# A change to a kernel

A Trainium2 kernel in Tile for eight cores. Each change is traced through the code before it is run; then its result is given, and at the end why.

## The inputs

From the reference program:

~~~python
kernel_name = 'mk_xattn_ffn_d1_seqx_r4_51124d'
~~~

The reference program's inputs, by name, type and shape, before any split over the cores:

~~~text
x: bfloat16 [2, 1024, 256]
ctx_1024: bfloat16 [2, 77, 256]
L0_xattn_Wq: bfloat16 [256, 256]
L0_xattn_Wkv: bfloat16 [32, 256]
L0_xattn_Wc: bfloat16 [256, 256]
L0_ffn_w1: bfloat16 [8, 1024, 256]
L0_ffn_w2: bfloat16 [8, 256, 512]
L0_ffn_router_w: bfloat16 [8, 256]
~~~

## The kernel

This version passes the check below. Lines that stand in the diff are not repeated here, as marked.

~~~python
# ... lines 1 to 5 stand in the diff
ACTF = mybir.ActivationFunctionType
AX = mybir.AxisListType
ENG = mybir.EngineType
NK = 77
C = 96
HB = [(0, 6), (6, 6), (12, 4)]
def input_shard_spec():
    return {
        "x": ("core_a", ("core_b", "hbm"), None),
        "ctx_1024": ("core_a", None, None),
        "L0_ffn_w1": (("core_a", "core_b", "hbm"), None, None),
        "L0_ffn_w2": (("core_a", "core_b", "hbm"), None, None),
    }
def kernel(tc, ins, outs):
    with (
        tc.sbuf_pool(name="sb", bufs=1) as sb,
        tc.psum_pool(name="ps", bufs=3) as ps,
        tc.psum_pool(name="ps2", bufs=4) as ps2,
        tc.psum_pool(name="ps1", bufs=1) as ps1,
        tc.manual_schedule(engines={ENG.PE, ENG.Activation, ENG.DVE, ENG.Pool, ENG.SP}),
    ):
        body(tc, ins, outs, sb, ps, ps2, ps1)
def body(tc, ins, outs, sb, ps, ps2, ps1):
    nc = tc.nc
    x, ctx = ins["x"], ins["ctx_1024"]
    Wq, Wkv, Wc = ins["L0_xattn_Wq"], ins["L0_xattn_Wkv"], ins["L0_xattn_Wc"]
    w1, w2, rw = ins["L0_ffn_w1"], ins["L0_ffn_w2"], ins["L0_ffn_router_w"]
    out = outs[0]
    groups = [list(range(8))]
    PE, ACT, DVE, POOL, SP = nc.tensor, nc.scalar, nc.vector, nc.gpsimd, nc.sync
    def pa(shape, dt=F32):
        return ps.tile(shape, dt, name="pa", tag="pa")
    def pb(shape, dt=F32):
# ... lines 39 to 48 stand in the diff
    SP.dma_start(out=wkv_sb[:], in_=Wkv[:, :])
    w1_sb = tl("w1_sb", [128, 2, 4, 256])
    SP.dma_start(out=w1_sb[:], in_=w1[0].rearrange("(g p n) d -> p g n d", g=2, p=128))
    w2_sb = tl("w2_sb", [128, 2, 512])
    SP.dma_start(out=w2_sb[:], in_=w2[0].rearrange("(k p) i -> p k i", p=128))
    wc_sb = tl("wc_sb", [128, 2, 256])
    SP.dma_start(out=wc_sb[:], in_=Wc[:, :].rearrange("(k p) d -> p k d", p=128))
    rw_sb = tl("rw_sb", [8, 256])
    SP.dma_start(out=rw_sb[:], in_=rw[:, :])
    ones_bf = tl("ones_bf", [128, 128])
    DVE.memset(ones_bf[:], 1.0)
    nones = tl("nones", [128, 1])
    DVE.memset(nones[:], -1.0)
    warm = tl("warm", [128, 1], F32)
    DVE.memset(warm[:], 0.0)
    ACT.activation(warm[:], warm[:], ACTF.Exp)
    nhalf = tl("nhalf", [128, 2], F32)
    DVE.memset(nhalf[:], -0.5)
    ident = tl("ident", [128, 128])
    POOL.affine_select(out=ident[:], in_=ones_bf[:], compare_op=ALU.is_equal, fill=0.0, base=0,
                       pattern=[[-1, 128]], channel_multiplier=1)
    hmask = tl("hmask", [96, 6, NK])
    POOL.affine_select(out=hmask[:], in_=ones_bf[:96, 0:1].unsqueeze(2).broadcast_to([96, 6, NK]),
# ... lines 72 to 111 stand in the diff
        xoT = tl("xoT", [128, 2, 256])
        t = pa([128, 2, 256], BF)
        for i in range(2):
# ... lines 115 to 173 stand in the diff
                               pattern=[[0, 17]], channel_multiplier=cm)
        utri = tl("utri", [128, 128])
        POOL.affine_select(out=utri[:], in_=ones_bf[:], compare_op=ALU.is_gt, fill=0.0, base=0,
                           pattern=[[1, 128]], channel_multiplier=-1)
# ... lines 178 to 308 stand in the diff
                for z in range(2):
                    PE.matmul(m[:, c], wc_sb[:, k, 128 * c:128 * c + 128], rwT[:, k, z],
                              start=k == 0 and z == 0, stop=k == 1 and z == 1)
# ... lines 312 to 317 stand in the diff
        srt = tl("srt", [128, 2, 8], F32)
        msk = tl("msk", [128, 2, 8])
        gs = tl("gs", [128, 2, 8], F32)
        ge = tl("ge", [128, 2, 8], F32)
        gsum = tl("gsum", [128, 2], F32)
        rgs = tl("rgs", [128, 2], F32)
        cw = tl("cw", [128, 2, 8])
        pos = tl("pos", [128, 2, 8])
        oh = tl("oh", [128, 2, 8, C])
        st2 = tl("st2", [128, 2, 6], F32)
        mv2 = tl("mv2", [128, 2, 2], F32)
        ve2 = tl("ve2", [128, 2], F32)
        rs2 = tl("rs2", [128, 2], F32)
        nb2 = tl("nb2", [128, 2], F32)
        def attn_pv(i):
            m = pb([128, 16, 17])
            first = True
            for z, n in ((0, 115), (1, 116)):
                for tr in range(5):
                    c = (4 * z + tr) if tr < 4 else 8 + z
                    if z == 0:
                        PE.matmul(m[:, 3 * tr:3 * tr + 2], pT[:n, i, c], vbd[:n, z], start=first, stop=False)
                        first = False
# ... lines 341 to 347 stand in the diff
            DVE.reciprocal(rd[:], m[:, :, 16:17])
            DVE.tensor_tensor(out=o_sb[:, i], in0=m[:, :, 0:16], in1=rd[:].broadcast_to([128, 16, 16]), op=ALU.mult)
        def attn_t(i):
            t = pb([128, 2, 128], BF)
            for k in range(2):
                PE.transpose(t[:, k, :], o_sb[:, i, 8 * k:8 * k + 8].rearrange("p a b -> p (a b)"), ident[:])
            ACT.copy(oT[:, :, 128 * i:128 * i + 128], t[:])
        def router_mm(i):
            tt = slice(128 * i, 128 * i + 128)
            g = pb([128, 8])
            for k in range(2):
                for z in range(2):
                    PE.matmul(g[:], xoT[:, k, tt], rwT[:, k, z], start=k == 0 and z == 0, stop=False)
            for k in range(2):
                for z in range(2):
# ... lines 363 to 371 stand in the diff
            DVE.tensor_scalar(out=gs[:, i], in0=g[:], scalar1=srt[:, i, 0:1], scalar2=None, op0=ALU.subtract)
        def pos_mm(i):
            p = pb([128, 8])
            if i:
                PE.matmul(p[:], ones_bf[:], msk[:, 0], start=True, stop=False)
# ... lines 377 to 391 stand in the diff
            DVE.tensor_tensor(
                out=oh[:, i, 4 * hf:4 * hf + 4], in0=iota[:, 4 * hf:4 * hf + 4],
                in1=pos[:, i, 4 * hf:4 * hf + 4].unsqueeze(2).broadcast_to([128, 4, C]), op=ALU.is_equal)
        def gates(i):
            ACT.activation(ge[:, i], gs[:, i], ACTF.Exp, scale=rs2[:, i:i + 1], accum_out=gsum[:, i:i + 1])
        def gates_n(i):
            DVE.reciprocal(rgs[:, i:i + 1], gsum[:, i:i + 1])
# ... lines 399 to 433 stand in the diff
        for j in range(4):
            s = pa([128, 2, 2 * C])
            for db in range(2):
# ... lines 437 to 443 stand in the diff
        def gate_up(u):
            q, j = units[u]
            s = pa([128, 2, 2, C])
            for gu in range(2):
                for e in range(2):
                    for k in range(2):
                        c0 = 256 * gu + 128 * k
                        PE.matmul(s[:, gu, e], wall[q][:, 2 * j + e, c0:c0 + 128], xs[:, j, k, C * e:C * e + C],
                                  start=k == 0, stop=k == 1)
            gl = tl("gl", [128, 2, C], bufs=3)
            ACT.activation(gl[:], s[:, 0], ACTF.Silu)
            yy = tl("yy", [128, 2, C], bufs=3)
            DVE.tensor_tensor(out=yy[:], in0=s[:, 1], in1=gl[:], op=ALU.mult)
            ybuf[u] = yy
        def down(u):
            q, j = units[u]
            for e in range(2):
                PE.matmul(yt[j][:, e], ybuf[u][:, e], wall[q][:, 2 * j + e, 512:768],
                          start=q == 0 and e == 0, stop=q == 3 and e == 1)
        cs = tl("cs", [C, 8], F32)
        cwT = tl("cwT", [C, 8, 256])
        def combine_weights():
            m = pa([C, 8])
            for e in range(8):
                for i in range(2):
                    PE.matmul(m[:, e:e + 1], oh[:, i, e], cw[:, i, e:e + 1], start=i == 0, stop=i == 1)
            DVE.tensor_copy(cs[:], m[:])
        def combine_matrix(j):
            t = pa([C, 2, 256], BF)
# ... lines 473 to 508 stand in the diff
~~~

## The check

Each version is built for the chip and then run in the instruction-level simulator with its race detector on. The run must end, and the outputs must be finite and agree with the reference within bounds. A version can fail by a data race, a semaphore race, a deadlock, NaN or inf, wrong values, a read of memory that it has not written, or a refusal by the build. The simulator fills memory that was never written with NaN and refuses most reads of bytes that still belong to an earlier tile. Tile gives a tile its slot at its first write; tiles of one tag take their slots in the order in which the code first writes them, while other ready work may be reordered; a deadlock over slots is found when the kernel is built.

## Change 1, to the kernel above

~~~diff
--- before.py
+++ after.py
@@ -1,5 +1,6 @@
 import concourse.bass as bass
 from concourse import mybir
+from concourse.libnrt import PhysicalAddress, get_dma_mask_from_physical, logical_to_physical_core_id
 BF = mybir.dt.bfloat16
 F32 = mybir.dt.float32
 ALU = mybir.AluOpType
@@ -39,10 +40,10 @@
         return ps2.tile(shape, dt, name="pb", tag="pb")
     def tl(name, shape, dt=BF, **kw):
         return sb.tile(shape, dt, name=name, **kw)
+    wq_sb = tl("wq_sb", [128, 2, 256])
+    SP.dma_start(out=wq_sb[:], in_=Wq[:, :].rearrange("(k p) d -> p k d", p=128))
     ctx_sb = tl("ctx_sb", [NK, 256])
-    SP.dma_start(out=ctx_sb[:], in_=ctx[0])
-    wq_sb = tl("wq_sb", [128, 2, 256])
-    ACT.dma_start(out=wq_sb[:], in_=Wq[:, :].rearrange("(k p) d -> p k d", p=128))
+    ACT.dma_start(out=ctx_sb[:], in_=ctx[0])
     xo_sb = tl("xo_sb", [128, 2, 256])
     SP.dma_start(out=xo_sb[:], in_=x[0].rearrange("(p n) d -> p n d", p=128))
     wkv_sb = tl("wkv_sb", [32, 256])
@@ -72,40 +73,42 @@
                        compare_op=ALU.is_ge, fill=0.0, base=0, pattern=[[-16, 6], [0, NK]], channel_multiplier=1)
     POOL.affine_select(out=hmask[:], in_=hmask[:], compare_op=ALU.is_ge, fill=0.0, base=15,
                        pattern=[[16, 6], [0, NK]], channel_multiplier=-1)
-    kbd = tl("kbd", [102, 6, NK])
-    POOL.affine_select(out=kbd[96:102], in_=nones[96:102].unsqueeze(2).broadcast_to([6, 6, NK]),
-                       compare_op=ALU.is_equal, fill=0.0, base=0, pattern=[[-1, 6], [0, NK]], channel_multiplier=1)
+    kbd = tl("kbd", [103, 6, NK])
+    POOL.affine_select(out=kbd[96:103], in_=nones[96:103].unsqueeze(2).broadcast_to([7, 6, NK]),
+                       compare_op=ALU.is_equal, fill=0.0, base=-1, pattern=[[-1, 6], [0, NK]], channel_multiplier=1)
     kbdf = kbd[:].rearrange("p a b -> p (a b)")
     pid = DVE.partition_id()
-    mst = tl("mst", [128, 2, 3, 102])
+    mst = tl("mst", [128, 2, 3, 104])
     DVE.memset(mst[:], 0.0)
-    qa = tl("qa", [102, 3, 256])
+    DVE.memset(mst[:, :, :, 96:97], 1.0)
+    qa = tl("qa", [103, 3, 256])
     DVE.memset(qa[64:96, 2], 0.0)
+    DVE.memset(qa[96:97, :, 128:256], 1.0)
     rep = tl("rep", [NK, 3, NK])
-    DVE.tensor_copy(rep[:], ident[:NK, :NK].unsqueeze(1).broadcast_to([NK, 3, NK]))
     repf = rep[:].rearrange("p a b -> p (a b)")
+    fill_ps = ps1.tile([128, 512], F32, name="fill", tag="px")
+    def fill(n, cols=512):
+        for _ in range(n):
+            PE.matmul(fill_ps[:, :cols], ones_bf[:], ones_bf[:].unsqueeze(1).broadcast_to([128, 4, 128])
+                      .rearrange("p a b -> p a b")[:, :cols // 128], start=True, stop=True)
     allr = tl("allr", [128, 8, 2, 256])
     wloc = tl("wloc", [NK, 1], F32)
     wall8 = tl("wall8", [NK, 8], F32)
     wp = [tl(f"wp{q}", [128, 6, 128]) for q in range(4)]
     wall = [tl(f"wall{q}", [128, 8, 768]) for q in range(4)]
     with tc.collective(replica_groups=groups, shared_outs=[w[:] for w in wall] + [allr[:], wall8[:]], sems=7) as cc:
+        fill(4)
         t = pa([128, 2, 128], BF)
         for k in range(2):
             PE.transpose(t[:, k, 0:NK], ctx_sb[:, 128 * k:128 * k + 128], ident[:NK, :NK])
         ctxT = tl("ctxT", [128, 2, NK])
-        DVE.tensor_copy(ctxT[:], t[:, :, 0:NK])
+        ACT.copy(ctxT[:], t[:, :, 0:NK])
+        fill(1, 256)
         wqj = tl("wqj", [128, 2, 256])
         wqm = tl("wqm", [128, 2], F32)
-        ACT.activation(wqj[:, 0], wq_sb[:, 0], ACTF.Copy, scale=-1.0 / 256, accum_out=wqm[:, 0:1])
-        DVE.tensor_scalar(out=wqj[:, 1], in0=wq_sb[:, 1], scalar1=-1.0 / 256, scalar2=None, op0=ALU.mult,
-                          op1=ALU.add, accum_out=wqm[:, 1:2])
-        t = pa([128, 2, 256], BF)
-        for db in range(2):
-            for k in range(2):
-                PE.transpose(t[:, db, 128 * k:128 * k + 128], wq_sb[:, k, 128 * db:128 * db + 128], ident[:])
-        wqT = tl("wqT", [128, 2, 256])
-        ACT.copy(wqT[:], t[:])
+        for k in range(2):
+            DVE.tensor_scalar(out=wqj[:, k], in0=wq_sb[:, k], scalar1=-1.0 / 256, scalar2=None, op0=ALU.mult,
+                              op1=ALU.add, accum_out=wqm[:, k:k + 1])
         wqc = tl("wqc", [128, 2, 256])
         for k in range(2):
             DVE.tensor_scalar(out=wqc[:, k], in0=wq_sb[:, k], scalar1=wqm[:, k:k + 1], scalar2=None, op0=ALU.add)
@@ -115,59 +118,62 @@
             for k in range(2):
                 PE.transpose(t[:, k, 128 * i:128 * i + 128], xo_sb[:, i, 128 * k:128 * k + 128], ident[:])
         ACT.copy(xoT[:], t[:])
-        m = pb([128, 2, NK])
-        for db in range(2):
-            for k in range(2):
-                PE.matmul(m[:, db, :], wqc[:, k, 128 * db:128 * db + 128], ctxT[:, k, :], start=k == 0, stop=k == 1)
-        kq = tl("kq", [128, 2, NK])
-        ACT.copy(kq[:], m[:])
         st1 = tl("st1", [128, 2, 6], F32)
         mv1 = tl("mv1", [128, 2, 2], F32)
         ve1 = tl("ve1", [128, 2], F32)
         rs1 = tl("rs1", [128, 2], F32)
+        DVE.bn_stats(out=st1[:, 0], in_=xo_sb[:, 0])
+        m = pb([128, 2, NK])
+        for db in range(2):
+            for k in range(2):
+                PE.matmul(m[:, db, :], wqc[:, k, 128 * db:128 * db + 128], ctxT[:, k, :], start=k == 0, stop=k == 1)
+        kq = tl("kq", [128, 2, NK])
+        DVE.tensor_copy(kq[:], m[:])
+        fill(1, 256)
+        sc = pb([128, 2, NK])
         for i in range(2):
-            DVE.bn_stats(out=st1[:, i], in_=xo_sb[:, i])
+            for k in range(2):
+                PE.matmul(sc[:, i], xoT[:, k, 128 * i:128 * i + 128], kq[:, k, :], start=k == 0, stop=k == 1)
+        smx = tl("smx", [128, 2], F32)
+        eq = tl("eq", [128, 2, NK])
+        ties = tl("ties", [128, 2], F32)
+        rtb = tl("rtb", [128, 2])
+        DVE.bn_stats(out=st1[:, 1], in_=xo_sb[:, 1])
+        DVE.tensor_reduce(out=smx[:], in_=sc[:], axis=AX.X, op=ALU.max)
         for i in range(2):
             DVE.bn_aggr(out=mv1[:, i], in_=st1[:, i])
+        for i in range(2):
+            DVE.tensor_scalar(out=eq[:, i], in0=sc[:, i], scalar1=smx[:, i:i + 1], scalar2=None, op0=ALU.is_equal,
+                              op1=ALU.add, accum_out=ties[:, i:i + 1])
         DVE.tensor_scalar(out=ve1[:].unsqueeze(2), in0=mv1[:, :, 1:2], scalar1=1e-5, scalar2=None, op0=ALU.add)
         POOL.tensor_tensor(out=rs1[:], in0=ve1[:], in1=nhalf[:], op=ALU.pow)
+        with nc.allow_low_precision(reason="reciprocals of small counts"):
+            DVE.reciprocal(rtb[:], ties[:])
         t = pa([128, 2, 32], BF)
         for k in range(2):
             PE.transpose(t[:, k, :], wkv_sb[:, 128 * k:128 * k + 128], ident[:32, :32])
         wkvT = tl("wkvT", [128, 2, 32])
         wkrep = tl("wkrep", [128, 2, 6, 16])
         ACT.copy(wkrep[:], t[:, :, 0:16].unsqueeze(2).broadcast_to([128, 2, 6, 16]))
-        ACT.copy(wkvT[:], t[:])
-        sc = pb([128, 2, NK])
-        for i in range(2):
-            for k in range(2):
-                PE.matmul(sc[:, i], xoT[:, k, 128 * i:128 * i + 128], kq[:, k, :], start=k == 0, stop=k == 1)
-        smx = tl("smx", [128, 2], F32)
-        eq = tl("eq", [128, 2, NK])
-        ties = tl("ties", [128, 2], F32)
-        rtb = tl("rtb", [128, 2])
-        DVE.tensor_reduce(out=smx[:], in_=sc[:], axis=AX.X, op=ALU.max)
-        for i in range(2):
-            DVE.tensor_scalar(out=eq[:, i], in0=sc[:, i], scalar1=smx[:, i:i + 1], scalar2=None, op0=ALU.is_equal,
-                              op1=ALU.add, accum_out=ties[:, i:i + 1])
-        with nc.allow_low_precision(reason="reciprocals of small counts"):
-            DVE.reciprocal(rtb[:], ties[:])
+        t2 = pa([128, 2, 256], BF)
+        for db in range(2):
+            for k in range(2):
+                PE.transpose(t2[:, db, 128 * k:128 * k + 128], wq_sb[:, k, 128 * db:128 * db + 128], ident[:])
         mk = pb([96, NK])
         for k in range(2):
             PE.matmul(mk[:], wkrep[:, k].rearrange("p a b -> p (a b)"), ctxT[:, k, :], start=k == 0, stop=k == 1)
         ksb = tl("ksb", [96, NK])
+        wqT = tl("wqT", [128, 2, 256])
+        ACT.copy(wqT[:], t2[:])
         ACT.copy(ksb[:], mk[:])
-        POOL.tensor_tensor(out=kbd[0:96], in0=ksb[:].unsqueeze(1).broadcast_to([96, 6, NK]), in1=hmask[:], op=ALU.mult)
-        xn = tl("xn", [128, 2, 256])
-        for i in range(2):
-            DVE.tensor_scalar(out=xn[:, i], in0=xo_sb[:, i], scalar1=mv1[:, i, 0:1], scalar2=rs1[:, i:i + 1],
-                              op0=ALU.subtract, op1=ALU.mult)
+        ACT.copy(wkvT[:], t[:])
         mw = pb([NK, 1])
         for i in range(2):
             PE.matmul(mw[:], eq[:, i], rtb[:, i:i + 1], start=i == 0, stop=i == 1)
         ACT.copy(wloc[:], mw[:])
         cc.remote_dma_broadcast_einops(wall8[:], wloc[:], remote_sem=cc.sems[6], repeat="R p f -> S p (R f)")
         cc.wait_inc(cc.sems[6], 16, acquire=[wall8[:]])
+        POOL.tensor_tensor(out=kbd[0:96], in0=ksb[:].unsqueeze(1).broadcast_to([96, 6, NK]), in1=hmask[:], op=ALU.mult)
         hm2 = tl("hm2", [116, 2, 2, 17])
         for z, s, b0, cm in ((0, 0, 76, -1), (0, 1, -77, 1), (1, 0, 38, -1), (1, 1, -39, 1)):
             POOL.affine_select(out=hm2[:, z, s], in_=ones_bf[:116, 0:17], compare_op=ALU.is_ge, fill=0.0, base=b0,
@@ -178,131 +184,157 @@
         iota = tl("iota", [128, 8, C])
         POOL.iota(iota[:], pattern=[[0, 8], [1, C]], base=1, channel_multiplier=0,
                   allow_small_or_imprecise_dtypes=True)
-        t = pa([128, 2, 256], BF)
-        for i in range(2):
-            for k in range(2):
-                PE.transpose(t[:, k, 128 * i:128 * i + 128], xn[:, i, 128 * k:128 * k + 128], ident[:])
-        xnT = tl("xnT", [128, 2, 256])
-        DVE.tensor_copy(xnT[:], t[:])
         mv = pb([NK, 16])
         for k in range(2):
             PE.matmul(mv[:], ctxT[:, k, :], wkvT[:, k, 16:32], start=k == 0, stop=k == 1)
+        xn = tl("xn", [128, 2, 256])
+        xnT = tl("xnT", [128, 2, 256])
+        def normed(i):
+            DVE.tensor_scalar(out=xn[:, i], in0=xo_sb[:, i], scalar1=mv1[:, i, 0:1], scalar2=rs1[:, i:i + 1],
+                              op0=ALU.subtract, op1=ALU.mult)
+            t = pa([128, 2, 128], BF)
+            for k in range(2):
+                PE.transpose(t[:, k, :], xn[:, i, 128 * k:128 * k + 128], ident[:])
+            ACT.copy(xnT[:, :, 128 * i:128 * i + 128], t[:])
+        def queries(i):
+            tt = slice(128 * i, 128 * i + 128)
+            m = pa([96, 3, 128])
+            for b in range(3):
+                n = 96 if b < 2 else 64
+                for k in range(2):
+                    PE.matmul(m[:n, b], wqT[:, k, 96 * b:96 * b + n], xnT[:, k, tt], start=k == 0, stop=k == 1)
+            return m
+        def q_store(i, m):
+            tt = slice(128 * i, 128 * i + 128)
+            ACT.copy(qa[0:96, 0:2, tt], m[:, 0:2])
+            ACT.copy(qa[0:64, 2, tt], m[0:64, 2])
         w2v = w2_sb[:].rearrange("p k (i q) -> p k q i", q=4)
-        def weights(q):
+        def weights_t(q):
             t = pa([128, 6, 128], BF)
             for g in range(2):
                 for k in range(2):
                     PE.transpose(t[:, 2 * g + k, :], w1_sb[:, g, q, 128 * k:128 * k + 128], ident[:])
             for k in range(2):
                 PE.transpose(t[:, 4 + k, :], w2v[:, k, q, :], ident[:])
+            return t
+        def weights_s(q, t):
             ACT.copy(wp[q][:], t[:])
             cc.remote_dma_broadcast_einops(wall[q][:], wp[q][:].rearrange("p a b -> p (a b)"),
                                            remote_sem=cc.sems[q], repeat="R p f -> S p R f")
-        m0 = pa([96, 2, 256])
-        for b in range(2):
-            for k in range(2):
-                PE.matmul(m0[:, b], wqT[:, k, 96 * b:96 * b + 96], xnT[:, k, :], start=k == 0, stop=k == 1)
-        m1 = pa([64, 256])
-        for k in range(2):
-            PE.matmul(m1[:], wqT[:, k, 192:256], xnT[:, k, :], start=k == 0, stop=k == 1)
-        ACT.copy(qa[0:96, 0:2], m0[:])
+        fill(2)
+        normed(0)
+        normed(1)
+        fill(1, 256)
+        q0 = queries(0)
+        q_store(0, q0)
+        q1 = queries(1)
         wk = tl("wk", [NK, 1], F32)
         mkc = tl("mkc", [NK, 1], F32)
-        mk25 = tl("mk25", [NK, 1], F32)
         dmask = tl("dmask", [NK, NK])
-        v18 = tl("v18", [NK, 18])
+        v17 = tl("v17", [NK, 17])
+        vbd = tl("vbd", [116, 2, 2, 17])
         off = (pid // 4) * 4
+        DVE.tensor_copy(rep[:], ident[:NK, :NK].unsqueeze(1).broadcast_to([NK, 3, NK]))
         DVE.tensor_reduce(out=wk[:], in_=wall8[:, bass.ds(off, 4)], axis=AX.X, op=ALU.add)
         DVE.tensor_scalar(out=mkc[:], in0=wk[:], scalar1=0.0, scalar2=-1e30, op0=ALU.is_equal, op1=ALU.mult)
         DVE.tensor_scalar(out=dmask[:], in0=ident[:NK, :NK], scalar1=mkc[:], scalar2=None, op0=ALU.mult)
-        DVE.tensor_copy(qa[0:64, 2], m1[:])
         pT = tl("pT", [116, 2, 11, 128])
+        rm = {}
+        def rowmax_mm(i, b):
+            nh = HB[b][1]
+            m = pb([128, 6, NK])
+            rm[i, b] = m
+            mm = m[:, 0:nh].rearrange("p a b -> p (a b)")
+            if i:
+                PE.matmul(mm, qa[0:97, b, 128:256], kbdf[0:97, 0:NK * nh], start=True, stop=True)
+            else:
+                PE.matmul(mm, qa[0:96, b, 0:128], kbdf[0:96, 0:NK * nh], start=True, stop=False)
+        def rowmax_mask(b):
+            nh = HB[b][1]
+            PE.matmul(rm[0, b][:, 0:nh], ones_bf[:NK, :], dmask[:].unsqueeze(1).broadcast_to([NK, nh, NK]),
+                      start=False, stop=True)
         def rowmax(i, b):
-            h0, nh = HB[b]
-            m = pb([128, 6, NK])
-            mm = m[:, 0:nh].rearrange("p a b -> p (a b)")
-            PE.matmul(mm, qa[0:96, b, 128 * i:128 * i + 128], kbdf[0:96, 0:NK * nh], start=True, stop=False)
-            PE.matmul(m[:, 0:nh], ones_bf[:NK, :], dmask[:].unsqueeze(1).broadcast_to([NK, nh, NK]),
-                      start=False, stop=True)
-            DVE.tensor_reduce(out=mst[:, i, b, 96:96 + nh], in_=m[:, 0:nh], axis=AX.X, op=ALU.max)
+            nh = HB[b][1]
+            DVE.tensor_reduce(out=mst[:, i, b, 97:97 + nh], in_=rm[i, b][:, 0:nh], axis=AX.X, op=ALU.max)
         def rowmax_t(i):
-            t = pa([102, 3, 128], BF)
+            t = pa([103, 3, 128], BF)
             for b in range(3):
-                PE.transpose(t[:, b, :], mst[:, i, b], ident[:])
-            ACT.copy(qa[96:102, :, 128 * i:128 * i + 128], t[96:102])
+                PE.transpose(t[:, b, :], mst[:, i, b, 0:103], ident[:])
+            ACT.copy(qa[96:103, :, 128 * i:128 * i + 128], t[96:103])
         def chunk(s, i, b, col, n):
             PE.matmul(s[:n], kbdf[:, col:col + n], qa[:, b, 128 * i:128 * i + 128], start=True, stop=True)
-        def probs_a(i):
+        def probs(i, z):
             s = pa([128, 4, 128])
-            for tr in range(4):
-                chunk(s[:, tr], i, tr // 2, 231 * (tr % 2), 115)
-            ACT.activation(pT[:115, i, 0:4], s[:115], ACTF.Exp, scale=0.25, bias=bab[:115, 0:1])
-        def probs_b(i):
-            s = pa([128, 4, 128])
-            for tr in range(4):
-                chunk(s[:, tr], i, tr // 2, 231 * (tr % 2) + 115, 116)
-            ACT.activation(pT[:116, i, 4:8], s[:116], ACTF.Exp, scale=0.25, bias=bab[:116, 1:2])
-        def probs_c(i):
-            s = pa([128, 3, 128])
-            chunk(s[:, 0], i, 2, 0, 115)
-            chunk(s[:, 1], i, 2, 115, 116)
-            chunk(s[:, 2], i, 2, 231, 77)
-            ACT.activation(pT[:115, i, 8], s[:115, 0], ACTF.Exp, scale=0.25, bias=bab[:115, 0:1])
-            ACT.activation(pT[:116, i, 9], s[:116, 1], ACTF.Exp, scale=0.25, bias=bab[:116, 1:2])
-            ACT.activation(pT[:NK, i, 10], s[:NK, 2], ACTF.Exp, scale=0.25, bias=mk25[:])
+            if z < 2:
+                n = 115 + z
+                for tr in range(4):
+                    chunk(s[:, tr], i, tr // 2, 231 * (tr % 2) + 115 * z, n)
+                ACT.activation(pT[:n, i, 4 * z:4 * z + 4], s[:n], ACTF.Exp, scale=0.25)
+            else:
+                for c, (col, n) in enumerate(((0, 115), (115, 116), (231, 77))):
+                    chunk(s[:, c], i, 2, col, n)
+                ACT.activation(pT[:115, i, 8], s[:115, 0], ACTF.Exp, scale=0.25)
+                ACT.activation(pT[:116, i, 9], s[:116, 1], ACTF.Exp, scale=0.25)
+                ACT.activation(pT[:NK, i, 10], s[:NK, 2], ACTF.Exp, scale=0.25)
+        rowmax_mm(0, 0)
+        t = pb([128, NK])
+        PE.matmul(t[:], ones_bf[:NK, :], dmask[:], start=True, stop=True)
+        rowmax_mask(0)
+        ACT.copy(kbd[96:97], t[96:97].unsqueeze(1).broadcast_to([1, 6, NK]))
+        q_store(1, q1)
         rowmax(0, 0)
+        rowmax_mm(0, 1)
+        rowmax_mask(1)
         rowmax(0, 1)
+        rowmax_mm(0, 2)
+        rowmax_mask(2)
         rowmax(0, 2)
-        weights(0)
-        DVE.tensor_scalar(out=v18[:, 0:16], in0=mv[:], scalar1=wk[:], scalar2=None, op0=ALU.mult)
-        DVE.tensor_copy(v18[:, 16:17], wk[:])
-        DVE.tensor_scalar(out=mk25[:], in0=mkc[:], scalar1=0.25, scalar2=None, op0=ALU.mult)
-        DVE.tensor_copy(v18[:, 17:18], mk25[:])
-        vr = pa([128, 2, 18])
-        PE.matmul(vr[:115, 0], repf[:, 0:115], v18[:], start=True, stop=True)
-        PE.matmul(vr[:116, 1], repf[:, 115:231], v18[:], start=True, stop=True)
+        w0 = weights_t(0)
+        weights_s(0, w0)
+        rowmax_mm(1, 0)
         rowmax(1, 0)
-        bab = tl("bab", [116, 2], F32)
-        vbd = tl("vbd", [116, 2, 2, 17])
+        rowmax_t(0)
+        rowmax_mm(1, 1)
+        rowmax(1, 1)
+        rowmax_mm(1, 2)
+        rowmax(1, 2)
+        probs(0, 0)
+        w1t = weights_t(1)
+        DVE.tensor_scalar(out=v17[:, 0:16], in0=mv[:], scalar1=wk[:], scalar2=None, op0=ALU.mult)
+        DVE.tensor_copy(v17[:, 16:17], wk[:])
+        probs(0, 1)
+        weights_s(1, w1t)
+        rowmax_t(1)
+        probs(0, 2)
+        vr = pb([128, 2, 17])
+        PE.matmul(vr[:115, 0], repf[:, 0:115], v17[:], start=True, stop=True)
+        PE.matmul(vr[:116, 1], repf[:, 115:231], v17[:], start=True, stop=True)
         for z, n in ((0, 115), (1, 116)):
-            ACT.copy(bab[:n, z:z + 1], vr[:n, z, 17:18])
-        rowmax_t(0)
-        rowmax(1, 1)
-        rowmax(1, 2)
-        for z, n in ((0, 115), (1, 116)):
-            DVE.tensor_tensor(out=vbd[:n, z], in0=vr[:n, z, 0:17].unsqueeze(1).broadcast_to([n, 2, 17]),
+            DVE.tensor_tensor(out=vbd[:n, z], in0=vr[:n, z].unsqueeze(1).broadcast_to([n, 2, 17]),
                               in1=hm2[:n, z], op=ALU.mult)
-        weights(1)
-        probs_a(0)
-        probs_b(0)
-        rowmax_t(1)
-        probs_c(0)
-        probs_a(1)
-        probs_b(1)
-        probs_c(1)
-        px = ps1.tile([128, 2, 256], F32, name="px", tag="px")
-        x2 = tl("x2", [128, 2, 256], F32)
         rwm = tl("rwm", [8, 1], F32)
         rwj = tl("rwj", [8, 256])
         DVE.tensor_scalar(out=rwj[:], in0=rw_sb[:], scalar1=-1.0 / 256, scalar2=None, op0=ALU.mult, op1=ALU.add,
                           accum_out=rwm[:])
+        t = pa([128, 2, 256], BF)
+        for db in range(2):
+            for k in range(2):
+                PE.transpose(t[:, db, 128 * k:128 * k + 128], wc_sb[:, k, 128 * db:128 * db + 128], ident[:])
+        wcT = tl("wcT", [128, 2, 256])
+        DVE.tensor_copy(wcT[:], t[:])
         rwc = tl("rwc", [8, 256], F32)
         DVE.tensor_scalar(out=rwc[:], in0=rw_sb[:], scalar1=rwm[:], scalar2=None, op0=ALU.add)
         rwhl = tl("rwhl", [8, 2, 256])
         DVE.tensor_copy(rwhl[:, 0], rwc[:])
         DVE.tensor_tensor(out=rwhl[:, 1], in0=rwc[:], in1=rwhl[:, 0], op=ALU.subtract)
+        probs(1, 0)
         t = pb([128, 2, 2, 8], BF)
         for z in range(2):
             for k in range(2):
                 PE.transpose(t[:, k, z, :], rwhl[:, z, 128 * k:128 * k + 128], ident[:8, :8])
         rwT = tl("rwT", [128, 2, 2, 8])
         DVE.tensor_copy(rwT[:], t[:])
-        t = pb([128, 2, 256], BF)
-        for db in range(2):
-            for k in range(2):
-                PE.transpose(t[:, db, 128 * k:128 * k + 128], wc_sb[:, k, 128 * db:128 * db + 128], ident[:])
-        wcT = tl("wcT", [128, 2, 256])
-        DVE.tensor_copy(wcT[:], t[:])
+        probs(1, 1)
         m = pb([128, 2, 8])
         for c in range(2):
             for k in range(2):
@@ -312,6 +344,9 @@
         gw = tl("gw", [128, 2, 2, 8])
         DVE.tensor_copy(gw[:, :, 0], m[:])
         DVE.tensor_tensor(out=gw[:, :, 1], in0=m[:], in1=gw[:, :, 0], op=ALU.subtract)
+        probs(1, 2)
+        px = [None, None]
+        x2 = tl("x2", [128, 2, 256], F32)
         o_sb = tl("o_sb", [128, 2, 16, 16])
         oT = tl("oT", [128, 2, 256])
         xb = tl("xb", [128, 2, 256])
@@ -341,7 +376,7 @@
                     else:
                         for s in range(2):
                             PE.matmul(m[:, 3 * tr + 1 + s], pT[:n, i, c], vbd[:n, z, s], start=False, stop=False)
-            PE.matmul(m[:, 15], pT[:NK, i, 10], v18[:, 0:17], start=False, stop=True)
+            PE.matmul(m[:, 15], pT[:NK, i, 10], v17[:], start=False, stop=True)
             return m
         def attn_norm(i, m):
             rd = tl("rd", [128, 16, 1], F32, bufs=2)
@@ -363,9 +398,10 @@
                     PE.matmul(g[:], oT[:, k, tt], gw[:, k, z], start=False, stop=k == 1 and z == 1)
             return g
         def residual(i):
-            PE.matmul(px[:, i], ident[:], xo_sb[:, i], start=True, stop=False)
-            for k in range(2):
-                PE.matmul(px[:, i], oT[:, k, 128 * i:128 * i + 128], wcT[:, k, :], start=False, stop=k == 1)
+            px[i] = ps1.tile([128, 256], F32, name="px", tag="px") if i == 0 else pb([128, 256])
+            PE.matmul(px[i][:], ident[:], xo_sb[:, i], start=True, stop=False)
+            for k in range(2):
+                PE.matmul(px[i][:], oT[:, k, 128 * i:128 * i + 128], wcT[:, k, :], start=False, stop=k == 1)
         def top2(i, g):
             DVE.max(out=srt[:, i], in_=g[:])
             DVE.tensor_scalar(out=msk[:, i], in0=g[:], scalar1=srt[:, i, 1:2], scalar2=None, op0=ALU.is_ge)
@@ -377,15 +413,17 @@
             PE.matmul(p[:], utri[:], msk[:, i], start=i == 0, stop=True)
             return p
         def stats2(i):
-            DVE.bn_stats(out=st2[:, i], in_=px[:, i])
+            DVE.bn_stats(out=st2[:, i], in_=px[i][:])
             DVE.bn_aggr(out=mv2[:, i], in_=st2[:, i])
             DVE.tensor_scalar(out=ve2[:, i:i + 1], in0=mv2[:, i, 1:2], scalar1=1e-5, scalar2=None, op0=ALU.add)
             POOL.tensor_tensor(out=rs2[:, i:i + 1], in0=ve2[:, i:i + 1], in1=nhalf[:, 0:1], op=ALU.pow)
         def apply2(i):
             DVE.scalar_tensor_tensor(out=nb2[:, i:i + 1], in0=mv2[:, i, 0:1], scalar=-1.0, in1=rs2[:, i:i + 1],
                                      op0=ALU.mult, op1=ALU.mult)
-            ACT.activation(xb[:, i], px[:, i], ACTF.Identity, scale=rs2[:, i:i + 1], bias=nb2[:, i:i + 1])
-            ACT.copy(x2[:, i], px[:, i])
+            ACT.activation(xb[:, i], px[i][:], ACTF.Identity, scale=rs2[:, i:i + 1], bias=nb2[:, i:i + 1])
+        def apply2_dve(i):
+            DVE.tensor_scalar(out=xb[:, i], in0=px[i][:], scalar1=mv2[:, i, 0:1], scalar2=rs2[:, i:i + 1],
+                              op0=ALU.subtract, op1=ALU.mult)
         def positions(i, p):
             DVE.scalar_tensor_tensor(out=pos[:, i], in0=p[:], scalar=1.0, in1=msk[:, i], op0=ALU.add, op1=ALU.mult)
         def onehot(i, hf):
@@ -399,35 +437,37 @@
             DVE.tensor_scalar(out=cw[:, i], in0=ge[:, i], scalar1=rgs[:, i:i + 1], scalar2=None, op0=ALU.mult)
         m = attn_pv(0)
         attn_norm(0, m)
-        weights(2)
+        w2t = weights_t(2)
         attn_t(0)
+        weights_s(2, w2t)
         g0 = router_mm(0)
         residual(0)
         m = attn_pv(1)
         top2(0, g0)
+        p0 = pos_mm(0)
         stats2(0)
-        p0 = pos_mm(0)
+        attn_norm(1, m)
         positions(0, p0)
-        attn_norm(1, m)
-        weights(3)
+        w3t = weights_t(3)
         attn_t(1)
         g1 = router_mm(1)
         residual(1)
+        weights_s(3, w3t)
         onehot(0, 0)
-        onehot(0, 1)
+        top2(1, g1)
+        p1 = pos_mm(1)
+        stats2(1)
+        positions(1, p1)
         gates(0)
         apply2(0)
-        top2(1, g1)
-        stats2(1)
-        p1 = pos_mm(1)
-        positions(1, p1)
+        ACT.copy(x2[:, 0], px[0][:])
+        onehot(0, 1)
         onehot(1, 0)
         gates(1)
-        apply2(1)
+        ACT.copy(x2[:, 1], px[1][:])
+        ACT.activation(warm[:], warm[:], ACTF.Silu)
+        apply2_dve(1)
         onehot(1, 1)
-        ACT.activation(warm[:], warm[:], ACTF.Silu)
-        gates_n(0)
-        gates_n(1)
         for q in range(4):
             cc.wait_inc(cc.sems[q], 16, acquire=[wall[q][:]])
         xs = tl("xs", [128, 4, 2, 2 * C])
@@ -437,7 +477,9 @@
                 for i in range(2):
                     PE.matmul(s[:, db], xb[:, i, 128 * db:128 * db + 128],
                               oh[:, i, 2 * j:2 * j + 2].rearrange("p a b -> p (a b)"), start=i == 0, stop=i == 1)
-            (ACT.copy if j % 2 else DVE.tensor_copy)(xs[:, j], s[:])
+            (ACT.copy if j >= 2 else DVE.tensor_copy)(xs[:, j], s[:])
+        gates_n(0)
+        gates_n(1)
         yt = [pb([C, 2, 256]) for j in range(4)]
         units = [(q, j) for q in range(4) for j in range(4)]
         ybuf = {}
@@ -473,36 +515,54 @@
             for e in range(2):
                 for i in range(2):
                     PE.transpose(t[:, e, 128 * i:128 * i + 128], oh[:, i, 2 * j + e], ident[:])
-            for e in range(2):
-                DVE.tensor_scalar(out=cwT[:, 2 * j + e], in0=t[:, e], scalar1=cs[:, 2 * j + e:2 * j + e + 1],
-                                  scalar2=None, op0=ALU.mult)
+            DVE.tensor_scalar(out=cwT[:, 2 * j], in0=t[:, 0], scalar1=cs[:, 2 * j:2 * j + 1], scalar2=None,
+                              op0=ALU.mult)
+            ACT.activation(cwT[:, 2 * j + 1], t[:, 1], ACTF.Copy, scale=cs[:, 2 * j + 1:2 * j + 2])
         ysb = tl("ysb", [C, 8, 256])
-        f = None
-        LOOK = 2
-        for u in range(len(units)):
+        f = [None, None]
+        def ys_copy(j):
+            ACT.copy(ysb[:, 2 * j], yt[j][:, 0])
+            DVE.tensor_copy(ysb[:, 2 * j + 1], yt[j][:, 1])
+        def combine(j):
+            if j == 0:
+                f[0] = ps1.tile([128, 256], F32, name="f0", tag="px")
+                f[1] = pb([128, 256])
+            for i in range(2):
+                for e in (2 * j, 2 * j + 1):
+                    PE.matmul(f[i][:], cwT[:, e, 128 * i:128 * i + 128], ysb[:, e], start=e == 0, stop=e == 7)
+        for u in range(16):
             gate_up(u)
             if u == 3:
                 combine_weights()
             if 4 <= u < 8:
                 combine_matrix(u - 4)
-            if u >= LOOK:
-                down(u - LOOK)
-            if u - LOOK >= 12:
-                j = u - LOOK - 12
-                (ACT.copy if j % 2 else DVE.tensor_copy)(ysb[:, 2 * j:2 * j + 2], yt[j][:])
-        for u in range(len(units) - LOOK, len(units)):
-            down(u)
-            j = u - 12
-            (ACT.copy if j % 2 else DVE.tensor_copy)(ysb[:, 2 * j:2 * j + 2], yt[j][:])
-        res = tl("res", [128, 2, 256])
+            if u >= 2:
+                down(u - 2)
+            if u >= 14:
+                ys_copy(u - 14)
+        down(14)
+        ys_copy(2)
+        combine(0)
+        down(15)
+        ys_copy(3)
+        for j in range(1, 4):
+            combine(j)
         for i in range(2):
-            f = pa([128, 256])
-            for e in range(8):
-                PE.matmul(f[:], cwT[:, e, 128 * i:128 * i + 128], ysb[:, e], start=e == 0, stop=e == 7)
-            DVE.tensor_tensor(out=res[:, i], in0=f[:], in1=x2[:, i], op=ALU.add)
-            cc.remote_dma_broadcast_einops(allr[:, :, i], res[:, i], remote_sem=cc.sems[4 + i],
-                                           repeat="R p f -> S p R f")
+            DVE.tensor_tensor(out=allr[:, 0, i], in0=f[i][:], in1=x2[:, i], op=ALU.add)
         ov = out[:].flatten_outer_dims().rearrange("(r p n) d -> p r n d", r=8, p=128)
-        for i in range(2):
-            cc.wait_inc(cc.sems[4 + i], 16, acquire=[allr[:, :, i]])
-            SP.dma_start(out=ov[:, :, i], in_=allr[:, :, i])
+        for arm in tc.SwitchCoreId([ENG.Pool, ENG.SP], n=128):
+            base = arm.logical - arm.logical % 8
+            phys = [logical_to_physical_core_id(base + r) for r in range(8)]
+            mask = [get_dma_mask_from_physical(p, phys[0]) for p in phys]
+            r = arm.logical % 8
+            for i in range(2):
+                if r:
+                    cc.remote_dma(allr[:, r, i], allr[:, 0, i], remote_sem=cc.sems[4 + i],
+                                  pid=PhysicalAddress.from_phys(phys[0]).pnc, routing_id=arm.pa.rid,
+                                  dma_engine_mask=mask[r])
+                else:
+                    cc.wait_inc(cc.sems[4 + i], sum(bin(mask[z]).count("1") for z in range(1, 8)),
+                                acquire=[allr[:, 1:8, i]])
+            if r == 0:
+                for i in range(2):
+                    SP.dma_start(out=ov[:, :, i], in_=allr[:, :, i])
~~~

### Trace

1. Hunks in order.
- Import of three libnrt helpers.
- Loads: `wq_sb` moves to SP, `ctx_sb` to ACT.
- `kbd` grows to 103 rows, `mst` to 104 columns, `qa` to 103 rows; two memsets to 1.0; `rep` is written later; `fill_ps` takes ps1 tag "px".
- `wqT`, `st1`, `kq` and `sc` are reordered; `kbd[0:96]` moves after the wall8 wait.
- `normed`, `queries`, `q_store`, `weights_t` and `weights_s` replace whole-tile code.
- The key mask moves from `bab`/`mk25` into row 96; `v17` replaces `v18`.
- `px` becomes one ps1 tile and one pb tile.
- The tail uses f0/f1, `ys_copy`, and a gather to rank 0 through `SwitchCoreId`.

2. Does the new `kbd` block put -1 in the right rows? `kbd[96:103]` is selected with `base=-1, pattern=[[-1, 6], [0, NK]], channel_multiplier=1`, so the value is p-1-a. At p=0 (row 96) no a in 0..5 gives zero, so the row is filled with 0. At p=1, a=0; at p=6 (row 102), a=5. Rows 97..102 carry the identity. The matching maxima go to `mst[:, i, b, 97:97 + nh]`, columns 97..102 for nh=6 and 97..100 for nh=4; the rest stay 0 from the full memset. `PE.transpose(t[:, b, :], mst[:, i, b, 0:103], ident[:])` yields 103 rows, and row 96 is the memset 1.0. Columns and rows agree.

3. Who writes row 96 of both matmul operands before each read?
- `qa[0:97, b, 128:256]` for i=1 reads row 96, written by `DVE.memset(qa[96:97, :, 128:256], 1.0)`.
- i=0 reads only `qa[0:96]`, and its mask comes from `rowmax_mask`.
- `kbd[96:97]` is written by ACT from `t[96:97]`, the ones-by-`dmask` product, whose every row is the mask.
- `rowmax_mm(1, 0)` stands after that copy in the code, so it reads the mask.
- `chunk` reads all 103 rows of `qa`; for i=0 rows 96 to 102 come from `rowmax_t(0)`, which precedes `probs(0, 0)`.
- Rows 64:96 of block 2 come from the old memset.

No unwritten byte is found here.

4. Do the values survive dropping the bias? The old form was exp(0.25*s + 0.25*mask). Now s already contains mask*1 - rowmax, with `scale=0.25`. A masked key gives about -1e30, so exp gives 0. `mkc` is 0 or -1e30, finite in bf16, and every `dmask` product is finite. The removed readers of `bab`, `mk25` and column 17 of `v18` go together; `attn_pv` now reads `v17[:]`, 17 wide, written before `vr`.

5. PSUM has 3+4+1 = 8 banks. Is tag pb stuck around `mv`? The order is m, sc, mk, mw, mv, rm00, t, rm01, rm02, rm10, rm11, rm12, vr. `mv` is now read only after `rowmax(1, 2)` on DVE. Under strict rotation of four, rm02 would need `mv`'s slot, and the DVE queue would reach the `v17` operation too late. Slots, however, come from a free pool: when rm02 is first written, `mv`, rm00, t and rm01 may be live. rm00 ends with `rowmax(0, 0)`, which needs only `rowmax_mask(0)`, and t ends with the ACT copy to `kbd[96:97]`. Neither depends on rm02, so a slot frees. Later rm tiles recycle the other three in the same way. No cycle exists.

6. Tag pa, three slots: t(wkv), t2, normed 0, normed 1, q0, q1, w0, rowmax_t(0), probs(0,0), w1t, probs(0,1), rowmax_t(1), probs(0,2). q1 is held until `q_store(1, q1)` on ACT, behind the kbd copy. That copy needs `dmask` and one pb tile, no later pa tile. w1t is stored by `weights_s(1, w1t)` before `rowmax_t(1)`. Even in rotation each predecessor ends earlier, so this tag also clears.

7. Accumulation: in `queries` each b does start then stop before the next b begins, so the cleared bits of a finished group do no harm; 3*128*4 = 1536 B fits a bank. `rowmax_mm(0, 0)` stays open while `t` is started, but `t` is another live tile and so another bank. The Trainium skill's PSUM page confines a first_mm clear to one bank and the quadrants written, so the open sum survives.

8. Tag px in ps1: fill, then `px[0]`, then f0. The last `fill` stands before `normed(0)`. `px[0]` is read last by `ACT.copy(x2[:, 0], px[0][:])`, long before `combine(0)`. `px[1]` in pb is read last by `apply2_dve(1)`, before the yt tiles need four slots. f1 needs a fifth pb tile while yt is live: at u=14 `down(12)` finishes yt[0] and `ys_copy(0)` releases it; `combine(0)` comes after. f0 and f1 lie in separate banks, so interleaving their groups is safe.

9. Are operands legal? The `fill` matmul writes a flat `[128, cols]` from a `[128, cols//128, 128]` view; element counts agree (512 and 256), one bank at most. Whether the builder demands equal ranks is not printed. ACT Copy with `scale=cs[...]` is a per-partition pointer, which ACTIVATE takes. `apply2_dve` has one PSUM tensor with fp32 pointer scalars. `allr[:, 0, i]` is an SBUF bf16 output with one PSUM input, `f[i]`, and one SBUF input, `x2`. Pool operands are all SBUF.

10. `xb`: `apply2(0)` uses rs2 and nb2, `apply2_dve(1)` subtracts the mean and scales, the same function. The moved `gates_n` writes `cw` before `combine_weights` at u=3. `combine(0)` reads `ysb[:, 0:2]` after `ys_copy(0)`; j=3 reads e=6,7 after `ys_copy(3)`. Flags start at e=0 and stop at e=7.

11. Tail: rank r from 1 to 7 sends its `allr[:, 0, i]` to `allr[:, r, i]` on rank 0. Rank 0's own slot 0 is local, so no two writers overlap. `cc.sems[4]` and `cc.sems[5]` are separate for i=0,1, and the wait sums the mask bit counts of z=1..7, the same masks the senders use. The skill warns that only the full count means data landed; the sum is that full count. SP stores after both waits, and its i=0 and i=1 slices are disjoint.

12. Only `if r == 0` stores `out`, where every rank stored it before. Would the others' unwritten output be compared? The output's sharding is not printed, so this remains an open risk. The store on rank 0 does cover all eight r.

13. Weighing: row 96, the slots, the banks and the counts all close. The remaining doubts are the sole store on rank 0 and the fill view's rank, both outside the printed lines. The riskiest new access is the read of `allr[:, 1:8, i]` on rank 0, closed by the summed-popcount `cc.wait_inc`. The forecast is a pass.

Verdict before the run: it passes the check (chance of passing: 70 in 100).

### Result

The version passed the check.

## Why change 1 passed

A near version read memory that it had not written, or went out of bounds:

~~~text
concourse.bass_interp.WorkerFailure: Worker process crashed during simulation: 2 (exit code 1), 3 (exit code 1), 4 (exit code 1), 6 (exit code 1), 7 (exit code 1), 8 (exit code 1)
Worker 2 raised RuntimeError: Attempt to read data for sbuf tensor allr_150 (id: 24) accessed memory that's partially uninitialized
(The other workers' errors are in this exception's `raised`, and on stderr.)
~~~

From that version to this one:

~~~diff
--- before.py
+++ after.py
@@ -550,5 +550,6 @@
         for i in range(2):
             DVE.tensor_tensor(out=allr[:, 0, i], in0=f[i][:], in1=x2[:, i], op=ALU.add)
-        for arm in tc.SwitchCoreId([ENG.Pool], n=128):
+        ov = out[:].flatten_outer_dims().rearrange("(r p n) d -> p r n d", r=8, p=128)
+        for arm in tc.SwitchCoreId([ENG.Pool, ENG.SP], n=128):
             base = arm.logical - arm.logical % 8
             phys = [logical_to_physical_core_id(base + r) for r in range(8)]
@@ -560,9 +561,8 @@
                                   pid=PhysicalAddress.from_phys(phys[0]).pnc, routing_id=arm.pa.rid,
                                   dma_engine_mask=mask[r])
+                else:
+                    cc.wait_inc(cc.sems[4 + i], sum(bin(mask[z]).count("1") for z in range(1, 8)),
+                                acquire=[allr[:, 1:8, i]])
             if r == 0:
                 for i in range(2):
-                    cc.wait_inc(cc.sems[4 + i], sum(bin(mask[z]).count("1") for z in range(1, 8)),
-                                acquire=[allr[:, 1:8, i]])
-        ov = out[:].flatten_outer_dims().rearrange("(r p n) d -> p r n d", r=8, p=128)
-        for i in range(2):
-            SP.dma_start(out=ov[:, :, i], in_=allr[:, :, i])
+                    SP.dma_start(out=ov[:, :, i], in_=allr[:, :, i])
~~~

The place most easily broken is the tail, where only rank 0 ever receives the whole of `allr`. Each other core writes only its own `allr[:, 0, i]` and pushes it with `cc.remote_dma(allr[:, r, i], allr[:, 0, i], ...)` to rank 0. Slots 1 to 7 therefore stay unwritten on seven cores. The line that keeps this right is `if r == 0:` around `SP.dma_start(out=ov[:, :, i], in_=allr[:, :, i])`, with `ENG.SP` added to the switch so that SP can branch.

In the near version that store stood after the switch and ran on every core. Its message shows the result: worker 2 read `allr_150` and found it "partially uninitialized". Six workers are listed as crashed, worker 2 among them. The rule is the checker's, a read of unwritten memory.

The wait also holds. `cc.wait_inc` executes nothing by itself; it makes this core's later accesses to the buffers in `acquire=` wait for the announced count. The SP read of `allr[:, :, i]` covers `allr[:, 1:8, i]`, so inside rank 0's arm it waits for the summed mask bits of the seven senders. Slot 0 is a local DVE write, which Tile orders.

On a chip. No chip run of this version is shown, and a pass in the simulator leaves that open.

The trace in hindsight. The forecast was right. Steps 11 and 12 decided it: rank 0 holds all eight slots and is the only one to store. Step 12 asked about uncompared outputs, but did not say that the guard is what stops seven cores reading unwritten `allr`; step 11's "SP stores after both waits" gives order only. The result settles both open doubts: the store on rank 0 alone satisfies the check, and the build takes the fill view. Step 9 rested on unprinted builder behaviour, step 12 on the unprinted output sharding; both said so. The recounts hold: 3+4+1 = 8 banks, 3*128*4 = 1536 B, row value p-1-a. One detail is false: step 8 says the last `fill` stands before `normed(0)`, but `fill(1, 256)` also follows `normed(1)`. That call still comes before `residual(0)`, where `px[0]` is first written, so the conclusion on tag px holds.

To carry over. When an all-to-all broadcast becomes a gather to one core, check that every read of the slots that other cores fill is confined to the core that receives them, and that the wait's `acquire=` covers those slots.
